# A change to a kernel

A Trainium2 kernel in raw Bass. Each change is traced through the code before it is run; then its result is given, and at the end why.

## The inputs

From the reference program:

~~~python
kernel_name = 'mk_adj_resnorm_d4_adj_r2_cb04d1'
~~~

The reference program's inputs, by name, type and shape:

~~~text
x: float32 [5000, 128]
adj: float32 [5000, 5000]
L0_gnn_h0: float32 [5000, 128]
L0_gnn_y: float32 [5000, 16]
L1_gnn_W1: float32 [64, 128]
L1_gnn_W2: float32 [64, 64]
L1_gnn_W3: float32 [64, 128]
L1_gnn_U1: float32 [2, 128, 128]
L1_gnn_U2: float32 [2, 128, 128]
L1_gnn_ln_g: float32 [128]
L1_gnn_ln_b: float32 [128]
L2_gnn_W: float32 [128, 128]
L2_gnn_a_l: float32 [4, 32]
L2_gnn_a_r: float32 [4, 32]
L2_gnn_bias: float32 [128]
L3_gnn_W: float32 [128, 128]
L3_gnn_a: float32 [256, 1]
L3_gnn_w_ih: float32 [384, 128]
L3_gnn_w_hh: float32 [384, 128]
L3_gnn_b_ih: float32 [384]
L3_gnn_b_hh: float32 [384]
~~~

## The kernel

This version passes the check below. Parts that the changes do not touch are left out, as marked.

~~~python
from contextlib import ExitStack
import concourse.bass as bass
from concourse import mybir
F32 = mybir.dt.float32
BF16 = mybir.dt.bfloat16
I32 = mybir.dt.int32
ALU = mybir.AluOpType
ACT = mybir.ActivationFunctionType
AX = mybir.AxisListType
N = 5000
F = 128
P = 125
NB = N // P
FA = F + 1
GC = 4
GW = GC * P
NG = NB // GC
PIECES = 5
PC = NB // PIECES
CLASSES = 16
ATT = 64
H = 4
D = F // H
DA = D + 1
# ... lines 25 to 30 left out
VW = NB * FA
VA, VB, VC, VD = 0, VW, 2 * VW, 3 * VW
XT = 4 * VW
KT = XT + N
EB = KT + N
RING = EB + 2 * N
SCR = RING + N
ARENA = SCR + N // 2
V2W = NB * H * DA
O2 = V2W
ERB = 2 * V2W
HB = ERB + H * N
HALF = N // 2
STEPS = [2.0 ** (8.0 / 2 ** k) for k in range(8)]
WINDOW = 24
# ... lines 46 to 53 left out
def gnn_kernel(nc, x, adj_tiles, adj_wide, h0, yT, w1T, w2T, w3T, u1T, u2T, ln_g, ln_b,
               g2_wT, a_l, a_r, bias2, g3_w, g3_a, w_ihT, w_hhT, b_ih, b_hh, x_saved, q_saved, att_saved, out):
    nat = lambda d: d.rearrange("(b p) f -> p b f", p=P)
    with ExitStack() as ctx:
        arena = ctx.enter_context(nc.sbuf_tensor("arena", [128, ARENA], F32))
        ident = ctx.enter_context(nc.sbuf_tensor("ident", [128, 128], F32))
        wt = ctx.enter_context(nc.sbuf_tensor("wt", [128, 2300], F32))
        turned = ctx.enter_context(nc.sbuf_tensor("turned", [P, 2, GW], F32))
        cols = ctx.enter_context(nc.sbuf_tensor("cols", [128, 416], F32))
        icols = ctx.enter_context(nc.sbuf_tensor("icols", [128, 8], I32))
        pair = ctx.enter_context(nc.sbuf_tensor("pair", [128, 2 * NB * H], F32))
# ... lines 65 to 70 stand in the diff
            return arena[0:P, at:at + NB * width].rearrange("p (b f) -> p b f", b=NB)
        def per_row(col, width=F):
            return col.broadcast_to([P, NB, width])
        def spread(row):
            return row.unsqueeze(1).broadcast_to([P, NB, F])
        def layer_norm(v, y, sq, stat, s_var, s_std, n):
# ... lines 77 to 81 left out
            v.tensor_tensor(y, y, per_row(mean), ALU.subtract)
# ... lines 83 to 90 left out
            v.reciprocal(var, var)
            v.drain()
            v.tensor_tensor(y, y, per_row(var), ALU.mult)
# ... lines 94 to 96 left out
        s_filled = ctx.enter_context(nc.semaphore("bank_filled"))
        s_emptied = ctx.enter_context(nc.semaphore("bank_emptied"))
        banks = {"used": 0}
        stat = cols[0:P, 0:2 * NB]
        recip = cols[0:P, 80:80 + NB * H]
        el = cols[0:P, 240:240 + NB * H]
        with nc.semaphore("s_zero") as s_zero, nc.semaphore("s_x") as s_x, nc.semaphore("s_id") as s_id, \
                nc.Block() as block:
            @block.gpsimd
            def _(g):
                g.memset(ident[:, :], 0.0).then_inc(s_zero, 1)
                g.wait_ge(s_zero, 1)
                g.affine_select(out=ident[:, :], in_=ident[:, :], compare_op=ALU.not_equal, fill=1.0,
                                base=0, pattern=[[-1, 128]], channel_multiplier=1).then_inc(s_id, 1)
# ... lines 111 to 118 stand in the diff
                sp.dma_start(wt[0:128, 192:448].rearrange("p (s f) -> p s f", s=2),
                             u1T.rearrange("s k f -> k s f")).then_inc(s_x, 16)
                sp.dma_start(wt[0:128, 448:704].rearrange("p (s f) -> p s f", s=2),
                             u2T.rearrange("s k f -> k s f")).then_inc(s_x, 16)
                sp.dma_start(wt[0:P, 704:832], ln_g.broadcast_to([P, F])).then_inc(s_x, 16)
# ... lines 124 to 129 stand in the diff
                v.memset(nodes(VA, FA)[:, :, F:FA], 1.0)
                v.memset(cols[:, :], 0.0)
                v.drain()
        with ExitStack() as c0:
            sem = lambda n: c0.enter_context(nc.semaphore("l0_" + n))
            SLOTS, QUAD = 5, 4
# ... lines 136 to 138 left out
            loaded = [sem(f"loaded{q}") for q in range(SLOTS)]
            s_gram, s_weights, s_abs, s_added = sem("gram"), sem("weights"), sem("abs"), sem("added")
            s_agg, s_norm, s_agg_kept, s_norm_kept = sem("agg"), sem("norm"), sem("agg_kept"), sem("norm_kept")
            ring = rows(EB, SLOTS * QW, 128)
            quad = lambda q: ring[0:P, (q % SLOTS) * QW:(q % SLOTS + 1) * QW]
            mags = lambda q: rows(VD + (q % 2) * QW, QW)
            mag_sum = lambda s: rows(VB + (s % 2) * QW, QW)
            gram = lambda k: ps[0:P, k, 0:GW]
            agg, norm = lambda s: ps[0:F, 4 + s % 2, 0:GW], lambda s: ps[0:P, 6 + s % 2, 0:GC]
            labels = lambda k: arena[32 * k:32 * k + CLASSES, XT:XT + N]
            block = c0.enter_context(nc.Block())
            @block.sync
            def _(sp):
                for q in range(QUADS):
                    s, i = divmod(q, PER)
                    if q >= SLOTS:
                        sp.wait_ge(s_agg, q - SLOTS + 1)
                        sp.wait_ge(s_abs, q - SLOTS + 1)
                    sp.dma_start(ring[:, (q % SLOTS) * QW:(q % SLOTS + 1) * QW],
                                 adj_wide[s * 128:(s + 1) * 128, i * QW:(i + 1) * QW])\
                      .then_inc(loaded[q % SLOTS], 16)
            @block.tensor
            def _(pe):
# ... lines 162 to 169 left out
                def aggregate(q):
# ... lines 171 to 174 left out
                    for k in range(QUAD):
                        c = i * QUAD + k
                        mm = pe.matmul(agg(s), nodes(VA, FA)[:, c, 0:F], quad(q)[:, k * GW:(k + 1) * GW],
                                       start=(c == 0), stop=(c == NB - 1))
                    mm.then_inc(s_agg, 1)
                def sum_weights(s):
# ... lines 181 to 183 left out
                    for c in range(GC):
                        for k in range(QUAD):
                            at = k * GW + c * P
                            mm = pe.matmul(norm(s)[:, c:c + 1], mag_sum(s)[:, at:at + P],
# ... lines 188 to 198 left out
            def _(v):
                def weights(q):
                    v.wait_ge(loaded[q % SLOTS], 16 * (q // SLOTS + 1))
# ... lines 202 to 222 left out
            def _(a):
                def keep(s):
                    a.wait_ge(s_agg, (s + 1) * PER)
                    a.activation(rows(KT + s * GW, GW, F), agg(s), ACT.Copy).then_inc(s_agg_kept, 1)
                    a.wait_ge(s_norm, s + 1)
                    a.activation(stat[:, s * GC:(s + 1) * GC], norm(s), ACT.Copy).then_inc(s_norm_kept, 1)
# ... lines 229 to 236 left out
        with nc.semaphore("l0_back") as s_back, nc.semaphore("l0_copied") as s_copied, nc.Block() as block:
            @block.tensor
            def _(pe):
                for g in range(NG):
                    if g >= 2:
                        pe.wait_ge(s_copied, g - 1)
                    for c in range(GC):
                        o = (g * GC + c) * P
                        mm = pe.transpose(ps[0:P, g % 2, c * F:(c + 1) * F], rows(KT + o, P, F), ident[:, :])
                    mm.then_inc(s_back, 1)
            @block.scalar
            def _(a):
                for g in range(NG):
                    a.wait_ge(s_back, g + 1)
# ... lines 251 to 259 stand in the diff
                def _(v):
                    prepare(v)
                    layer_norm(v, y, nodes(scratch_at, F), stat, s_var, s_std, 1)
                    v.memset(nodes(target, FA)[:, :, F:FA], 1.0)
                    v.drain().then_inc(s_done, 1)
                @block.scalar
                def _(a):
                    a.wait_ge(s_var, 1)
                    a.activation(stat[:, NB:2 * NB], stat[:, NB:2 * NB], ACT.Sqrt).then_inc(s_std, 1)
# ... lines 269 to 279 stand in the diff
            v.drain()
            v.tensor_scalar(norm, norm, 0.9, None, ALU.mult)
            v.drain()
            v.tensor_tensor(agg, agg, per_row(norm), ALU.mult)
            v.drain()
            v.tensor_tensor(x0, x0, agg, ALU.add)
            v.tensor_scalar(h, h, 0.1, None, ALU.mult)
            v.drain()
# ... lines 288 to 297 stand in the diff
                        if g >= 2:
                            pe.wait_ge(s_emptied, past + g - 1)
                        for c in range(GC):
                            mm = pe.transpose(ps[0:F, g % 2, c * P:(c + 1) * P],
                                              nodes(src, width)[:, g * GC + c, 0:F], ident[0:P, 0:P])
                        mm.then_inc(s_filled, 1)
                @block.scalar
                def _(a):
                    for g in range(NG):
                        a.wait_ge(s_filled, past + g + 1)
                        a.activation(rows(dst + g * GW, GW, F), ps[0:F, g % 2, 0:GW], ACT.Copy)\
                         .then_inc(s_emptied, 1)
        def keys_at(g):
            half = ATT * (g % 2)
            return arena[half:half + ATT, KT + g // 2 * GW:KT + (g // 2 + 1) * GW]
        def queries_at(g):
            half, at = ATT * (g % 2), KT + N // 2 + g // 2 * GW
            return arena[half:half + ATT, at:at + GW]
        def keys_and_queries(name):
            with nc.semaphore(name + "_p") as s_p, nc.semaphore(name + "_v") as s_v, \
                    nc.semaphore(name + "_q") as s_q, nc.Block() as block:
                half_q = rows(SCR, GW, ATT)
                @block.tensor
                def _(pe):
                    for g in range(NG):
                        xs = rows(XT + g * GW, GW, F)
                        if g:
                            pe.wait_ge(s_v, 3 * g)
                        pe.matmul(ps[0:ATT, 0, 0:GW], wt[0:F, 64:128], xs, start=True, stop=True)
                        pe.matmul(ps[0:ATT, 1, 0:GW], wt[0:F, 0:64], xs, start=True, stop=True)\
                          .then_inc(s_p, 1)
                        pe.wait_ge(s_v, 3 * g + 2)
                        pe.matmul(ps[0:ATT, 2, 0:GW], wt[0:ATT, 128:192], half_q, start=True, stop=True)\
                          .then_inc(s_q, 1)
                @block.scalar
                def _(a):
                    for g in range(NG):
                        a.wait_ge(s_p, g + 1)
                        a.activation(keys_at(g), ps[0:ATT, 0, 0:GW], ACT.Copy)\
                         .then_inc(s_v, 1)
                        a.activation(half_q, ps[0:ATT, 1, 0:GW], ACT.Copy).then_inc(s_v, 1)
                        a.wait_ge(s_q, g + 1)
                        a.activation(queries_at(g), ps[0:ATT, 2, 0:GW], ACT.Copy).then_inc(s_v, 1)
        own_queries = arena[0:P, EB:EB + NB * (ATT + 2)].rearrange("p (b f) -> p b f", b=NB)
        places = rows(SCR, NB).bitcast(I32)
        def keys_and_arranged_queries(name):
            with ExitStack() as c3:
                sem = lambda n: c3.enter_context(nc.semaphore(f"{name}_{n}"))
                s_first, s_key, s_half, s_second = sem("first"), sem("key"), sem("half"), sem("second")
                s_own, s_step, s_sum, s_ids, s_zero = sem("own"), sem("step"), sem("sum"), sem("ids"), sem("zero")
# ... lines 348 to 351 left out
                squares = arena[0:P, EB + N:EB + N + NB * ATT].rearrange("p (b f) -> p b f", b=NB)
                ones, above_diag = rows(RING, P), rows(RING + P, P)
                block = c3.enter_context(nc.Block())
                @block.gpsimd
                def _(gp):
                    gp.iota(numbers, pattern=[[P, NB]], base=0, channel_multiplier=1).then_inc(s_ids, 1)
                    gp.memset(above_diag, 1.0).then_inc(s_zero, 1)
                    gp.wait_ge(s_zero, 1)
                    gp.affine_select(out=above_diag, in_=above_diag, compare_op=ALU.is_gt, fill=0.0,
                                     base=0, pattern=[[1, P]], channel_multiplier=-1).then_inc(s_ids, 1)
                    gp.memset(ones, 1.0).then_inc(s_ids, 1)
                    gp.wait_ge(s_ids, 3)
# ... lines 364 to 445 left out
        def attention_step(name, v_attend, raw_attend, steps, rounds, span, spreads=(), arranged=False):
            with ExitStack() as c1:
                sem = lambda n: c1.enter_context(nc.semaphore(f"{name}_{n}"))
# ... lines 449 to 451 left out
                s_turn, s_taken, s_used, s_out = sem("turn"), sem("taken"), sem("used"), sem("out")
                if arranged:
# ... lines 454 to 456 left out
                if spreads:
                    loaded = [sem(f"loaded{q}") for q in range(PIECES)]
# ... lines 459 to 464 left out
                ring = rows(RING, N)
                work = [rows(EB, N), rows(EB + N, N), rows(XT, N)]
                query = [[wt[half:half + ATT, at:at + P] for half in (0, ATT)] for at in (960, 1085, 1210)]
                CANDS = 8 * N // span
# ... lines 469 to 476 left out
                sums = wt[0:P, 2124:2125 + WINDOW]
# ... lines 478 to 483 left out
                rank, equal = (rows(at, HALF // 2).bitcast(mybir.dt.int16) for at in (SCR, SCR + HALF // 2))
# ... lines 485 to 490 left out
                spread_from, spread_to = (VA, VC), (VC, VA)
                block = c1.enter_context(nc.Block())
                @block.sync
                def _(sp):
                    def adjacency(n):
                        r = n % NB
                        for q in range(PIECES):
                            if n:
                                sp.wait_ge(s_spread, (n - 1) * PIECES + q + 1)
                            sp.dma_start(ring[:, q * 1000:(q + 1) * 1000],
                                         adj_tiles[r * P:(r + 1) * P, q * 1000:(q + 1) * 1000])\
                              .then_inc(loaded[q], 16)
                    def chosen_rows(b):
                        if b == 0:
                            sp.wait_ge(s_placed, 16 * NB)
                        if b >= DEPTH:
                            sp.wait_ge(s_query_turned, b - DEPTH + 1)
# ... lines 508 to 513 stand in the diff
                    if arranged:
                        for b in range(DEPTH):
                            chosen_rows(b)
# ... lines 517 to 519 left out
                    for b in range(NB):
                        if arranged and b + DEPTH < NB:
# ... lines 522 to 525 left out
                if arranged:
                    @block.gpsimd
                    def _(gp):
# ... lines 529 to 537 left out
                        def scatter(b):
                            k = b % DEPTH
                            gp.wait_ge(s_ids, b + 1)
                            gp.wait_ge(s_out, b + 2)
                            gp.indirect_dma_start(out=att_saved, out_offset=bass.IndirectOffsetOnAxis(ap=row_ids[0:P, k:k + 1], axis=0),
# ... lines 543 to 551 left out
                def _(pe):
# ... lines 553 to 558 left out
                    def turn(b, g):
                        pe.wait_ge(s_taken, b * NG + g + 1)
                        for c in range(GC):
                            j = (g * GC + c) * P
# ... lines 563 to 565 left out
                    def multiply(b, g):
                        pe.wait_ge(s_taken, b * NG + g + 3)
                        for c in range(GC):
                            j = g * GC + c
# ... lines 570 to 572 left out
                    def attend(b):
                        pe.wait_ge(s_kept, b + 1)
                        pe.wait_ge(s_out, b + 1)
# ... lines 576 to 580 left out
                    def diffuse(n):
# ... lines 582 to 587 left out
                        for q in range(PIECES):
                            pe.wait_ge(loaded[q], 16 * n + 16)
# ... lines 590 to 596 left out
                    def turn_query(b):
                        pe.wait_ge(chosen_in[b % DEPTH], 16 * (b // DEPTH) + 16)
                        if b >= 3:
                            pe.wait_ge(s_out, b - 2)
# ... lines 601 to 626 left out
                def _(a):
                    a.sem_inc(s_copied, NG)
                    a.sem_inc(s_taken, 2)
                    a.sem_inc(s_out, 1)
# ... lines 631 to 649 left out
                    def take(b):
# ... lines 651 to 657 left out
                        a.activation(nodes(raw_attend, FA)[:, b:b + 1, :], acc_attend.unsqueeze(1),
                                     ACT.Copy).then_inc(s_out, 1)
# ... lines 660 to 688 left out
                def _(v):
# ... lines 690 to 692 left out
                    lo, hi = small[:, 2:3], small[:, 3:4]
# ... lines 694 to 846 left out
                    def candidates_up_to_hi(w, cand):
                        for half in range(2):
# ... lines 849 to 852 left out
                            for c in range(HALF // span):
                                at = 8 * (half * HALF // span + c)
# ... lines 855 to 936 left out
                    def keep(par):
# ... lines 938 to 945 left out
                        with v.If(ties > 0):
                            at = 8 if rounds > 1 else 0
# ... lines 948 to 951 left out
                    def step(b, u, tag, then, more_blocks=True, hinted=True):
# ... lines 953 to 970 left out
                        with on_vector(opened):
                            mass_above(cand, windows, hi, base)
# ... lines 973 to 980 left out
                        then.enter_context(on_vector(plain))
                        keep(u)
                        v.drain().then_inc(s_kept, 1)
                    def scale_spread():
                        raw, degree = nodes(VC, FA), stat[:, 0:NB]
                        v.wait_ge(s_diff_kept, NB)
                        v.tensor_copy(degree.unsqueeze(2), raw[:, :, F:FA])
                        v.drain()
                        v.reciprocal(degree, degree)
                        v.drain()
                        v.tensor_tensor(raw[:, :, 0:F], raw[:, :, 0:F], per_row(degree), ALU.mult)
# ... lines 992 to 1016 left out
                    with ExitStack() as then:
                        for b in range(straight + ROUNDS * ROUND, NB):
# ... lines 1019 to 1025 stand in the diff
                    for g in range(NG):
                        if g >= 2:
                            pe.wait_ge(s_a, g - 1)
                        for c in range(GC):
                            o = (g * GC + c) * P
                            z = ps[0:P, g % 2, c * F:(c + 1) * F]
                            for n, (at, weights) in enumerate(terms):
                                mm = pe.matmul(z, rows(at + o, P, F), wt[0:F, weights:weights + F],
                                               start=(n == 0), stop=(n == len(terms) - 1))
# ... lines 1035 to 1044 stand in the diff
                @block.vector
                def _(v):
                    body(v)
        def copy_stage(name, pairs):
            with nc.semaphore(name + "_c") as s_c, nc.Block() as block:
                @block.sync
                def _(sp):
# ... lines 1052 to 1069 stand in the diff
            keys_and_queries("l1q0")
            attention_step("s0", VA, VB, STEPS[0:6], 1, 2 * P)
            normalise(VB)
# ... lines 1073 to 1086 stand in the diff
                    y = nodes(VB, FA)[:, :, 0:F]
                    layer_norm(v, y, nodes(VD, F), stat, s_var, s_std, 1)
                    v.tensor_tensor(y, y, spread(wt[0:P, 704:832]), ALU.mult)
                    v.drain()
                    v.tensor_tensor(y, y, spread(wt[0:P, 832:960]), ALU.add)
                    v.drain()
                @block.scalar
                def _(a):
                    a.wait_ge(s_var, 1)
                    a.activation(stat[:, NB:2 * NB], stat[:, NB:2 * NB], ACT.Sqrt).then_inc(s_std, 1)
            finish_layer("l1f", lambda v: (v.tensor_tensor(
                nodes(VA, FA)[:, :, 0:F], nodes(VB, FA)[:, :, 0:F], nodes(VC, FA)[:, :, 0:F], ALU.add),
                v.drain()), VD, VA)
        def shift_terms(name, heads, width, values):
            with nc.semaphore(name + "_v") as s_v, nc.semaphore(name + "_t") as s_t, \
                    nc.semaphore(name + "_e") as s_e, nc.Block() as block:
                n = NB * heads
                per_head = cols[0:P, 400:400 + heads]
                highest = cols[0:heads, 404:405]
# ... lines 1106 to 1110 left out
                def _(v):
# ... lines 1112 to 1121 left out
                    v.tensor_tensor(by_node, by_node, top.unsqueeze(1).broadcast_to([P, NB, heads]), ALU.subtract)
# ... lines 1123 to 1128 left out
                    v.tensor_tensor(split, split,
                                    lift.rearrange("p (b h) -> p b h", h=heads).unsqueeze(3)
                                        .broadcast_to([P, NB, heads, width]), ALU.mult)
                    v.drain()
                @block.tensor
                def _(pe):
                    pe.wait_ge(s_v, 1)
                    pe.transpose(ps[0:heads, 0, 0:P], per_head, ident[0:P, 0:P]).then_inc(s_t, 1)
                    pe.wait_ge(s_v, 2)
                    pe.matmul(ps[0:P, 1, 0:heads], ONES[0:heads, :], diagonal, start=True, stop=True)\
                      .then_inc(s_t, 1)
                @block.scalar
                def _(a):
                    a.wait_ge(s_v, 3)
                    a.activation(reach, reach, ACT.Exp)
                    a.activation(lift, lift, ACT.Exp).then_inc(s_e, 1)
        def source_rows(name, heads, weights, hT, dst):
            with nc.semaphore(name + "_m") as s_m, nc.semaphore(name + "_e") as s_e, nc.Block() as block:
                @block.tensor
                def _(pe):
                    for n in range(heads * NG):
                        if n >= 4:
                            pe.wait_ge(s_e, n - 3)
                        g = n % NG
                        pe.matmul(ps[0:P, n % 4, 0:GW], weights(n // NG), rows(hT + g * GW, GW, F),
                                  start=True, stop=True).then_inc(s_m, 1)
                @block.scalar
                def _(a):
                    for n in range(heads * NG):
                        h = n // NG
                        a.wait_ge(s_m, n + 1)
                        a.activation(rows(dst + n * GW, GW), ps[0:P, n % 4, 0:GW], ACT.Relu,
                                     bias=cols[0:P, 412 + h:413 + h]).then_inc(s_e, 1)
                        if n % NG == NG - 1:
                            a.wait_ge(s_e, n + 1)
                            a.activation(rows(dst + h * N, N), rows(dst + h * N, N), ACT.Exp, scale=SLOPE - 1)
        def attend_l2():
            with ExitStack() as c2:
                sem = lambda n: c2.enter_context(nc.semaphore(f"l2_{n}"))
                SLOTS, WSLOTS, PASS = 3, 6, 2 * GW
                PAIRS = NB // 2
                loaded = [sem(f"loaded{q}") for q in range(SLOTS)]
                s_looped, s_open, s_weight = sem("looped"), sem("open"), sem("weight")
                s_used, s_kept, s_back, s_out = sem("used"), sem("kept"), sem("back"), sem("out")
# ... lines 1173 to 1177 left out
                sums = rows(HB + 15 * PASS, 2 * PASS, 128)
# ... lines 1179 to 1184 left out
                def _(sp):
                    for n in range(5 * PAIRS):
                        r, k = divmod(n, PAIRS)
                        if n >= SLOTS:
                            sp.wait_ge(s_open, n - SLOTS + 1)
                        for g in range(2):
                            sp.dma_start(slot(n)[:, g, :, :].rearrange("p c w -> p (c w)"),
                                         adj_wide[(2 * r + g) * 128:(2 * r + g + 1) * 128,
                                                  2 * k * GW:(2 * k + 2) * GW]).then_inc(loaded[n % SLOTS], 16)
                @block.gpsimd
                def _(gp):
                    for n in range(5 * PAIRS):
                        r, k = divmod(n, PAIRS)
                        for c in (2 * k, 2 * k + 1):
                            if c // 8 != r:
                                continue
                            at = (c % 4) * P
                            own = slot(n)[0:P, (c % 8) // 4, c % 2, at:at + P]
                            gp.wait_ge(loaded[n % SLOTS], 32 * (n // SLOTS + 1))
                            gp.tensor_tensor(own, own, ident[0:P, 0:P], ALU.add).then_inc(s_looped, 1)
                @block.scalar
                def _(a):
                    def open_entries(n):
                        a.wait_ge(loaded[n % SLOTS], 32 * (n // SLOTS + 1))
# ... lines 1209 to 1213 left out
                    def keep_pass(r):
                        for q in range(4):
# ... lines 1216 to 1218 left out
                            a.activation(sums[:, q * GW:(q + 1) * GW], ps[:, q, 0:GW], ACT.Copy).then_inc(s_kept, 1)
                    def keep_nodes(r):
                        for q in range(4):
# ... lines 1222 to 1224 left out
                            a.activation(out_view[:, b:b + GC, 2 * pr:2 * pr + 2, :],
                                         ps[0:P, 4 + q, :].rearrange("p (c t f) -> p c t f", c=GC, t=2)[:, :, :, 0:DA],
                                         ACT.Copy).then_inc(s_out, 1)
# ... lines 1228 to 1251 left out
                def _(pe):
                    def weigh(r, c, pr):
                        m = (r * NB + c) * H + 2 * pr
                        pe.wait_ge(s_weight, m + 2)
                        for g in range(2):
# ... lines 1257 to 1259 left out
                            for t in range(2):
                                at = (c * H + 2 * pr + t) * DA
# ... lines 1262 to 1265 left out
                    def turn_back(r):
                        for q in range(4):
                            pe.wait_ge(s_kept, 4 * r + q + 1)
                            if r:
                                pe.wait_ge(s_out, 4 * (r - 1) + q + 1)
# ... lines 1271 to 1281 left out
        def attend_l3(v_at, src_at, out_at):
            with ExitStack() as c2:
                sem = lambda n: c2.enter_context(nc.semaphore(f"l3_{n}"))
                SLOTS, WSLOTS = 6, 8
                PAIRS = NB // 2
                loaded = [sem(f"loaded{q}") for q in range(SLOTS)]
# ... lines 1288 to 1294 left out
                def _(sp):
                    for n in range(NG * PAIRS):
                        g, k = divmod(n, PAIRS)
                        if n >= SLOTS:
                            sp.wait_ge(s_open, n - SLOTS + 1)
                        sp.dma_start(slot(n), adj_wide[g * 128:(g + 1) * 128, 2 * k * GW:(2 * k + 2) * GW])\
                          .then_inc(loaded[n % SLOTS], 16)
                @block.scalar
                def _(a):
                    def keep(g):
                        a.wait_ge(s_used, (g + 1) * NB)
                        a.activation(nodes(out_at, FA)[:, g * GC:(g + 1) * GC, :], acc(g), ACT.Copy).then_inc(s_kept, 1)
                    for n in range(NG * PAIRS):
                        g, k = divmod(n, PAIRS)
                        a.wait_ge(loaded[n % SLOTS], 16 * (n // SLOTS + 1))
# ... lines 1310 to 1328 left out
                def _(pe):
                    for m in range(NG * NB):
                        g, c = divmod(m, NB)
                        pe.wait_ge(s_weight, m + 1)
                        if c == 0 and g >= 2:
                            pe.wait_ge(s_kept, g - 1)
                        for k in range(GC):
                            mm = pe.matmul(acc(g)[:, k, :], weight(m)[:, k * P:(k + 1) * P],
                                           nodes(v_at, FA)[:, c, :], start=(c == 0), stop=(c == NB - 1))
                        mm.then_inc(s_used, 1)
        def sum_of_values(name, v_at, dst):
            with nc.semaphore(name + "_z") as s_z, nc.semaphore(name + "_m") as s_m, nc.Block() as block:
                @block.vector
                def _(v):
                    v.memset(ONES, 1.0).then_inc(s_z, 1)
                @block.tensor
                def _(pe):
                    pe.wait_ge(s_z, 1)
                    for b in range(NB):
                        mm = pe.matmul(ps[0:P, 0, 0:F], ONES, nodes(v_at, FA)[:, b, 0:F],
                                       start=(b == 0), stop=(b == NB - 1))
                    mm.then_inc(s_m, 1)
                @block.scalar
                def _(a):
                    a.wait_ge(s_m, 1)
                    a.activation(dst, ps[0:P, 0, 0:F], ACT.Copy)
        def divide_by_degree(at, totals, scratch_at):
            def body(v):
                lone, r = recip[:, 0:NB], recip[:, NB:2 * NB]
                t, extra = nodes(at, FA)[:, :, 0:F], nodes(scratch_at, F)
                v.tensor_copy(r.unsqueeze(2), nodes(at, FA)[:, :, F:FA])
# ... lines 1360 to 1362 left out
                v.scalar_tensor_tensor(out=r, in0=lone, scalar=float(N), in1=r, op0=ALU.mult, op1=ALU.add)
                v.tensor_tensor(extra, spread(totals), per_row(lone), ALU.mult)
                v.drain()
                v.reciprocal(r, r)
                v.tensor_tensor(t, t, extra, ALU.add)
                v.drain()
                v.tensor_tensor(t, t, per_row(r), ALU.mult)
                v.drain()
            vector_stage(body)
        def linear_stage(jobs):
            past = banks["used"]
            banks["used"] += len(jobs)
            with nc.Block() as block:
                @block.tensor
                def _(pe):
                    for n, (products, _) in enumerate(jobs):
                        if n >= 4:
                            pe.wait_ge(s_emptied, past + n - 3)
                        for bank_part, lhsT, rhs, start, stop in products:
                            mm = pe.matmul(bank_part(ps[:, n % 4, :]), lhsT, rhs, start=start, stop=stop)
                        mm.then_inc(s_filled, 1)
                @block.scalar
                def _(a):
                    for n, (_, copies) in enumerate(jobs):
                        a.wait_ge(s_filled, past + n + 1)
                        for dst, bank_part in copies:
                            cp = a.activation(dst, bank_part(ps[:, n % 4, :]), ACT.Copy)
                        cp.then_inc(s_emptied, 1)
        def in_bank(parts, lo, hi):
            return lambda bank: bank[0:parts, lo:hi]
        def blockwise(src_T, weights, dst):
            return [([(in_bank(P, c * F, (c + 1) * F), rows(src_T + (g * GC + c) * P, P, F), weights, True, True)
                      for c in range(GC)], [dst(g)]) for g in range(NG)]
        if STOP >= 2:
            XS, XST, HT = VB, EB, EB + N
            W2, AR, B2, AL = wt[0:F, 0:128], wt[0:P, 128:256], wt[0:P, 256:384], 384
            al_col = wt[0:F, 900:901]
            with nc.semaphore("l2_w") as s_w, nc.semaphore("l2_s") as s_s, nc.semaphore("l2_d") as s_d, \
                    nc.Block() as block:
                @block.sync
                def _(sp):
                    sp.dma_start(W2, g2_wT).then_inc(s_w, 16)
                    sp.dma_start(AR, a_r.broadcast_to([P, F])).then_inc(s_w, 16)
# ... lines 1406 to 1411 stand in the diff
                @block.vector
                def _(v):
                    v.memset(wt[0:F, AL:AL + 4 * P], 0.0)
# ... lines 1415 to 1427 left out
                    v.reciprocal(down, down)
# ... lines 1429 to 1432 left out
                    v.reciprocal(norms, norms)
# ... lines 1434 to 1436 left out
                    v.tensor_tensor(xs, xv, per_row(up), ALU.mult)
# ... lines 1438 to 1443 left out
                def _(a):
                    a.wait_ge(s_d, 1)
                    a.activation(norms, norms, ACT.Sqrt).then_inc(s_s, 1)
                    a.wait_ge(s_d, 2)
                    a.activation(up, up, ACT.Ln).then_inc(s_s, 1)
            transposed(XS, F, XST)
            v2 = nodes(0, H * DA)
            linear_stage(blockwise(XST, W2, lambda g: (
                v2[:, g * GC:(g + 1) * GC, :].rearrange("p c (h d) -> p c h d", h=H)[:, :, :, 0:D],
                lambda bank: bank[0:P, :].rearrange("p (c h d) -> p c h d", c=GC, h=H)))
                + [([(in_bank(F, 0, GW), W2, rows(XST + g * GW, GW, F), True, True)],
                    [(rows(HT + g * GW, GW, F), in_bank(F, 0, GW))]) for g in range(NG)])
            def reached_logits(v):
                heads_of = v2.rearrange("p b (h d) -> p b h d", h=H)
                v.memset(heads_of[:, :, :, D:DA], 1.0)
                prod = nodes(ERB, F)
                for h in range(H):
                    v.tensor_tensor(prod[:, :, h * D:(h + 1) * D], heads_of[:, :, h, 0:D],
                                    AR[:, h * D:(h + 1) * D].unsqueeze(1).broadcast_to([P, NB, D]), ALU.mult)
                v.drain()
                v.tensor_reduce(el.rearrange("p (b h) -> p b h", h=H),
                                prod.rearrange("p b (h d) -> p b h d", h=H), AX.X, ALU.add)
                v.drain()
            vector_stage(reached_logits)
# ... lines 1468 to 1476 stand in the diff
                def _(v):
                    o4 = nodes(O2, H * DA).rearrange("p b (h d) -> p b h d", h=H)
                    r4 = recip.rearrange("p (b h) -> p b h", h=H)
                    v.tensor_copy(r4.unsqueeze(3), o4[:, :, :, D:DA])
                    v.drain()
                    v.reciprocal(recip, recip)
# ... lines 1483 to 1503 left out
                    v.reciprocal(norms, norms)
                    v.drain()
                    v.tensor_tensor(norms, norms, act_n, ALU.mult)
# ... lines 1507 to 1512 stand in the diff
                def _(a):
                    a.wait_ge(s_v, 1)
                    a.activation(t2, y, ACT.Tanh, scale=0.5).then_inc(s_a, 1)
                    a.wait_ge(s_v, 2)
                    a.activation(norms, norms, ACT.Sqrt).then_inc(s_a, 1)
                    a.wait_ge(s_v, 3)
                    a.activation(act_n, norms, ACT.Tanh).then_inc(s_a, 1)
            finish_layer("l2f", lambda v: None, Y, VA)
        if STOP >= 3:
            V3, SRC, O3, XT3, WHT, HPT = VB, VC, VD, XT, EB + N, KT
            W3, A2, A1, WIH, WHH, BG = wt[0:F, 0:128], wt[0:P, 128:256], wt[0:F, 256:256 + P], 384, 768, 1152
            a1_col = wt[0:F, 2000:2001]
            with nc.semaphore("l3_w") as s_w, nc.Block() as block:
                @block.sync
                def _(sp):
                    loads = [(W3, g3_w), (A2, g3_a[F:2 * F, :].rearrange("f o -> o f").broadcast_to([P, F])),
                             (a1_col, g3_a[0:F, :]), (wt[0:F, WIH:WIH + 3 * F], w_ihT),
                             (wt[0:F, WHH:WHH + 3 * F], w_hhT),
                             (wt[0:P, BG:BG + 3 * F], b_ih.broadcast_to([P, 3 * F])),
                             (rows(HB, 3 * F), b_hh.broadcast_to([P, 3 * F]))]
                    for dst, src in loads:
                        sp.dma_start(dst, src).then_inc(s_w, 16)
                    sp.wait_ge(s_w, 16 * len(loads))
                @block.vector
                def _(v):
                    v.wait_ge(s_w, 16 * 7)
                    v.tensor_copy(A1, a1_col.broadcast_to([F, P]))
                    v.tensor_copy(wt[0:P, BG + 3 * F:BG + 4 * F], rows(HB + 2 * F, F))
                    v.tensor_tensor(wt[0:P, BG:BG + 2 * F], wt[0:P, BG:BG + 2 * F], rows(HB, 2 * F), ALU.add)
                    v.drain()
            transposed(VA, FA, XT3)
            linear_stage(blockwise(XT3, W3, lambda g: (
                nodes(V3, FA)[:, g * GC:(g + 1) * GC, 0:F],
                lambda bank: bank[0:P, :].rearrange("p (c f) -> p c f", c=GC)))
                + [([(in_bank(F, 0, GW), W3, rows(XT3 + g * GW, GW, F), True, True)],
                    [(rows(WHT + g * GW, GW, F), in_bank(F, 0, GW))]) for g in range(NG)])
            def reached_logits3(v):
                v.memset(nodes(V3, FA)[:, :, F:FA], 1.0)
                v.tensor_tensor(nodes(VD, F), nodes(V3, FA)[:, :, 0:F], spread(A2), ALU.mult)
                v.drain()
                v.tensor_reduce(el[:, 0:NB], nodes(VD, F), AX.X, ALU.add)
# ... lines 1554 to 1559 left out
            divide_by_degree(O3, TOTALS, EB)
            transposed(O3, FA, HPT)
            RZ, IN, HN, T3 = VB, VB + 2 * NB * F, EB, EB + NB * F
# ... lines 1563 to 1573 left out
            with nc.semaphore("l3_v") as s_v, nc.semaphore("l3_a") as s_a, nc.Block() as block:
                rz, i_n, h_n = nodes(RZ, 2 * F), nodes(IN, F), nodes(HN, F)
                xv = nodes(VA, FA)[:, :, 0:F]
                bias = lambda k, n=1: wt[0:P, BG + k * F:BG + (k + n) * F].unsqueeze(1).broadcast_to([P, NB, n * F])
# ... lines 1578 to 1598 left out
                @block.scalar
                def _(a):
                    a.wait_ge(s_v, 1)
# ... lines 1602 to 1609 stand in the diff
    import concourse.bacc as _bacc
    from concourse import mybir as _mybir
    from concourse.bass_utils import run_bass_kernel_spmd as _run
    i = {k: _np.asarray(v) for k, v in inputs.items()}
    adj, x, h0 = i["adj"][::-1, ::-1], i["x"][::-1], i["L0_gnn_h0"][::-1]
    tiles = adj.reshape(NB, P, NB, P).transpose(0, 3, 2, 1).reshape(N, N)
# ... lines 1616 to 1618 left out
    laid = {
        "x": x, "adj_tiles": tiles, "adj_wide": wide, "h0": h0, "yT": i["L0_gnn_y"][::-1].T,
# ... lines 1621 to 1634 left out
    args.append(nc.dram_tensor("x_saved", (N, F), F32, kind="Internal").ap())
    args.append(nc.dram_tensor("q_saved", (N, ATT + 1), F32, kind="Internal").ap())
    args.append(nc.dram_tensor("att_saved", (N, FA), F32, kind="Internal").ap())
    args.append(nc.dram_tensor("out_dram", (N, F), F32, kind="ExternalOutput").ap())
    gnn_kernel(nc, *args)
    return _run(nc, [arrays], core_ids=[0]).results[0]["out_dram"][::-1]
~~~

## The check

Each version is built for the chip and then run in the instruction-level simulator with its race detector on. The run must end, and the outputs must be finite and agree with the reference within bounds. A version can fail by a data race, a semaphore race, a deadlock, NaN or inf, wrong values, a read of memory that it has not written, or a refusal by the build. The simulator fills memory that was never written with NaN and refuses most reads of bytes that still belong to an earlier tile.

## Change 1, to the kernel above

~~~diff
--- before.py
+++ after.py
@@ -65,6 +65,11 @@
         chosen = ctx.enter_context(nc.sbuf_tensor("chosen", [128, DEPTH, ATT + 2], F32))
         row_ids = ctx.enter_context(nc.sbuf_tensor("row_ids", [128, 4], I32))
         ps = ctx.enter_context(nc.psum_tensor("ps", [128, 8, 512], F32))
+        def load_by_parts(sp, dst, src, semaphore):
+            for lo, hi in ((0, 112), (112, P)):
+                sp.dma_start(dst[lo:hi], src[lo:hi]).then_inc(semaphore, 16)
+        s_h0, s_saved, s_restored, s_attended, s_stored = (ctx.enter_context(nc.semaphore("x_" + n)) for n in (
+            "h0", "saved", "restored", "attended", "stored"))
         def rows(at, width, parts=P):
             return arena[0:parts, at:at + width]
         def nodes(at, width):
@@ -111,8 +116,7 @@
                 g.wait_ge(s_id, 1)
             @block.sync
             def _(sp):
-                sp.dma_start(nodes(VA, FA)[:, :, 0:F], nat(x)).then_inc(s_x, 16)
-                sp.dma_start(nodes(VC, FA)[:, :, 0:F], nat(h0)).then_inc(s_x, 16)
+                load_by_parts(sp, nodes(VA, FA)[:, :, 0:F], nat(x), s_x)
                 sp.dma_start(wt[0:128, 0:64], w1T).then_inc(s_x, 16)
                 sp.dma_start(wt[0:128, 64:128], w3T).then_inc(s_x, 16)
                 sp.dma_start(wt[0:64, 128:192], w2T).then_inc(s_x, 16)
@@ -124,6 +128,7 @@
                 sp.dma_start(wt[0:P, 832:960], ln_b.broadcast_to([P, F])).then_inc(s_x, 16)
                 for k in range(4):
                     sp.dma_start(arena[32 * k:32 * k + CLASSES, XT:XT + N], yT).then_inc(s_x, 16)
+                load_by_parts(sp, nodes(VC, FA)[:, :, 0:F], nat(h0), s_h0)
                 sp.wait_ge(s_x, 208)
             @block.vector
             def _(v):
@@ -251,9 +256,9 @@
                     a.activation(nodes(VB, FA)[:, g * GC:(g + 1) * GC, 0:F],
                                  ps[0:P, g % 2, :].rearrange("p (c f) -> p c f", c=GC), ACT.Copy)\
                      .then_inc(s_copied, 1)
-        def finish_layer(name, prepare, scratch_at, target):
+        def finish_layer(name, prepare, scratch_at, target, goes_to=None):
             with nc.semaphore(name + "_var") as s_var, nc.semaphore(name + "_std") as s_std, \
-                    nc.semaphore(name + "_done") as s_done, nc.semaphore(name + "_out") as s_out, \
+                    nc.semaphore(name + "_done") as s_done, \
                     nc.Block() as block:
                 y = nodes(target, FA)[:, :, 0:F]
                 @block.vector
@@ -269,11 +274,15 @@
                 @block.sync
                 def _(sp):
                     sp.wait_ge(s_done, 1)
-                    sp.dma_start(nat(x_saved), y).then_inc(s_out, 16)
-                    sp.wait_ge(s_out, 16)
+                    if goes_to is None:
+                        load_by_parts(sp, nat(x_saved), y, s_saved)
+                    else:
+                        load_by_parts(sp, nat(goes_to), y, s_stored)
+                        sp.wait_ge(s_stored, 32)
         def residual0(v):
             norm = stat[:, 0:NB]
             agg, x0, h = (nodes(at, FA)[:, :, 0:F] for at in (VB, VA, VC))
+            v.wait_ge(s_h0, 32)
             v.tensor_scalar(norm, norm, 1e-12, None, ALU.max)
             v.drain()
             v.reciprocal(norm, norm)
@@ -288,10 +297,14 @@
             v.tensor_tensor(x0, x0, h, ALU.add)
             v.drain()
         finish_layer("l0", residual0, VD, VA)
-        def transposed(src, width, dst):
+        def transposed(src, width, dst, meanwhile=None):
             past = banks["used"]
             banks["used"] += NG
             with nc.Block() as block:
+                if meanwhile:
+                    @block.sync
+                    def _(sp):
+                        meanwhile(sp)
                 @block.tensor
                 def _(pe):
                     for g in range(NG):
@@ -508,6 +521,8 @@
                             sp.wait_ge(s_ids, b - DEPTH + 1)
                         sp.dma_start(chosen[0:P, b % DEPTH, 0:ATT + 1], q_saved[b * P:(b + 1) * P, :])\
                           .then_inc(chosen_in[b % DEPTH], 16)
+                    if not arranged:
+                        sp.wait_ge(s_saved, 32)
                     if spreads:
                         for n in range(ahead_of_logits):
                             adjacency(n)
@@ -1019,7 +1034,7 @@
                             step(b, b % DEPTH, f"block{b}", then, more_blocks=b + 1 < NB)
                         v.br(name + "_over")
                     nc.switch_bb(name + "_over")
-        def mix_in(name, h_at, terms):
+        def mix_in(name, out_at, h_at, terms):
             with nc.semaphore(name + "_m") as s_m, nc.semaphore(name + "_a") as s_a, nc.Block() as block:
                 @block.tensor
                 def _(pe):
@@ -1035,10 +1050,11 @@
                         mm.then_inc(s_m, 1)
                 @block.vector
                 def _(v):
+                    v.wait_ge(s_restored, 32)
                     for g in range(NG):
                         v.wait_ge(s_m, g + 1)
-                        hs = nodes(h_at, FA)[:, g * GC:(g + 1) * GC, 0:F]
-                        v.tensor_tensor(hs, hs, ps[0:P, g % 2, :].rearrange("p (c f) -> p c f", c=GC),
+                        hs, sums = (nodes(at, FA)[:, g * GC:(g + 1) * GC, 0:F] for at in (h_at, out_at))
+                        v.tensor_tensor(sums, hs, ps[0:P, g % 2, :].rearrange("p (c f) -> p c f", c=GC),
                                         ALU.add).then_inc(s_a, 1)
         def vector_stage(body):
             with nc.Block() as block:
@@ -1052,18 +1068,19 @@
                     for dst, src in pairs:
                         sp.dma_start(dst, src).then_inc(s_c, 16)
                     sp.wait_ge(s_c, 16 * len(pairs))
-        def normalise(*ats):
+        def normalise(at, loaded=None):
             def body(v):
-                for at in ats:
-                    r = recip[:, 0:NB]
-                    v.tensor_copy(r.unsqueeze(2), nodes(at, FA)[:, :, F:FA])
-                    v.drain()
-                    v.reciprocal(r, r)
-                    v.drain()
-                    t = nodes(at, FA)[:, :, 0:F]
-                    v.tensor_tensor(t, t, per_row(r), ALU.mult)
-                    v.memset(nodes(at, FA)[:, :, F:FA], 1.0)
-                    v.drain()
+                if loaded is not None:
+                    v.wait_ge(loaded, 32)
+                r = recip[:, 0:NB]
+                v.tensor_copy(r.unsqueeze(2), nodes(at, FA)[:, :, F:FA])
+                v.drain()
+                v.reciprocal(r, r)
+                v.drain()
+                t = nodes(at, FA)[:, :, 0:F]
+                v.tensor_tensor(t, t, per_row(r), ALU.mult)
+                v.memset(nodes(at, FA)[:, :, F:FA], 1.0)
+                v.drain()
             vector_stage(body)
         if STOP >= 1:
             transposed(VA, FA, XT)
@@ -1073,14 +1090,14 @@
             transposed(VB, FA, XT)
             keys_and_arranged_queries("l1q1")
             attention_step("s1", VB, VD, STEPS[0:7], WINDOW // 8, P, SPREADS, True)
-            copy_stage("l1o", [(nodes(VD, FA), att_saved.rearrange("(b p) f -> p b f", p=P))])
-            normalise(VD, VA)
-            transposed(VC, FA, KT)
-            transposed(VB, FA, XT)
+            transposed(VC, FA, KT, lambda sp: load_by_parts(
+                sp, nodes(VD, FA), att_saved.rearrange("(b p) f -> p b f", p=P), s_attended))
+            transposed(VB, FA, XT, lambda sp: load_by_parts(sp, nodes(VC, FA)[:, :, 0:F], nat(x_saved), s_restored))
+            normalise(VA)
             transposed(VA, FA, EB)
+            normalise(VD, loaded=s_attended)
             transposed(VD, FA, EB + N)
-            copy_stage("l1b", [(nodes(VB, FA)[:, :, 0:F], nat(x_saved)), (nodes(VC, FA)[:, :, 0:F], nat(x_saved))])
-            mix_in("l1m", VB, [(KT, 192), (XT, 448), (EB, 192 + F), (EB + N, 448 + F)])
+            mix_in("l1m", VB, VC, [(KT, 192), (XT, 448), (EB, 192 + F), (EB + N, 448 + F)])
             with nc.semaphore("l1_var") as s_var, nc.semaphore("l1_std") as s_std, nc.Block() as block:
                 @block.vector
                 def _(v):
@@ -1406,6 +1423,7 @@
                     sp.dma_start(B2, bias2.broadcast_to([P, F])).then_inc(s_w, 16)
                     sp.dma_start(al_col, a_l.rearrange("o f -> f o")).then_inc(s_w, 16)
                     sp.wait_ge(s_w, 64)
+                    sp.wait_ge(s_saved, 64)
                 norms, arg, up, down = (recip[:, k * NB:(k + 1) * NB] for k in range(4))
                 xv = nodes(VA, FA)[:, :, 0:F]
                 xs = nodes(XS, F)
@@ -1468,9 +1486,11 @@
             shift_terms("l2s", H, V2W // (NB * H), v2)
             source_rows("l2r", H, lambda h: wt[0:F, AL + h * P:AL + (h + 1) * P], HT, ERB)
             attend_l2()
-            copy_stage("l2b", [(nodes(ERB + 2 * NB * F, F), nat(x_saved))])
             Y, T2, X2 = ERB, ERB + NB * F, ERB + 2 * NB * F
             with nc.semaphore("l2_v") as s_v, nc.semaphore("l2_a") as s_a, nc.Block() as block:
+                @block.sync
+                def _(sp):
+                    load_by_parts(sp, nodes(X2, F), nat(x_saved), s_restored)
                 y, t2 = nodes(Y, F), nodes(T2, F)
                 norms, act_n = recip[:, 0:NB], stat[:, 0:NB]
                 @block.vector
@@ -1507,6 +1527,7 @@
                     v.drain()
                     v.tensor_tensor(y, y, per_row(norms), ALU.mult)
                     v.drain()
+                    v.wait_ge(s_restored, 64)
                     v.tensor_tensor(nodes(VA, FA)[:, :, 0:F], y, nodes(X2, F), ALU.add)
                     v.drain()
                 @block.scalar
@@ -1602,8 +1623,7 @@
                     a.activation(rz, rz, ACT.Tanh, scale=0.5).then_inc(s_a, 1)
                     a.wait_ge(s_v, 2)
                     a.activation(i_n, i_n, ACT.Tanh).then_inc(s_a, 1)
-            finish_layer("l3f", lambda v: None, T3, VA)
-        copy_stage("end", [(nat(out), nodes(VA, FA)[:, :, 0:F])])
+            finish_layer("l3f", lambda v: None, T3, VA, out)
 STOP = 3
 def kernel(**inputs):
     import numpy as _np
~~~

### Trace

1. The hunks, in order.
 - Setup: helper `load_by_parts`, two DMAs over partitions 0..112 and 112..125, +16 each; five kernel-long semaphores (h0, saved, restored, attended, stored).
 - First load: x goes in two parts on `s_x`; h0 into VC moves to the end, on `s_h0`.
 - `finish_layer`: loses `s_out` and its wait; saves VA to `x_saved` on `s_saved`, or to `goes_to` on `s_stored` with a wait for 32.
 - `residual0`: vector waits `s_h0` 32.
 - `transposed`: optional sync body `meanwhile`.
 - `attention_step`: sync waits `s_saved` 32 if not arranged.
 - `mix_in`: separate output and input, waits `s_restored` 32.
 - `normalise`: one buffer, optional wait.
 - Layer 1 tail: reordered; copy stages become background loads into VD and VC.
 - `l2_w`: sync waits `s_saved` 64.
 - Layer 2: X2 loads in the background, vector waits `s_restored` 64.
 - `l3f` stores straight to `out`; the end copy goes.

2. The `s_x` count. Before: x, h0, three w, two u, two ln, four yT make 13 DMAs, 208. After: x counts 2, h0 counts 0, the rest 11, so 13 and 208 again. The constant is right.

3. Can the late h0 load collide with layer 0? VC is 10320..15480. Layer 0 uses mags at VD (2 × 2000), mag_sum at VB (4000 of 5160), ring from EB, labels at XT, and KT. None falls in VC, which also had to keep h0 through layer 0 earlier. `v.wait_ge(s_h0, 32)` precedes every read of `h`, and 32 is the sum of both parts, so no partial count can meet it. Closed.

4. `load_by_parts` operands. `dst[lo:hi]` slices dim 0, the partitions, of a `p b f` view; the DRAM view from `nat` is sliced on the same p. The parts hold 112 and 13 rows, 125 in all, so nothing is missed. DMA reaches SBUF and DRAM only. Legal.

5. First save, `s_saved` 0 to 32. It reads VA 0:F after `s_done`, which follows `v.drain()`. Who may write VA while it runs? `transposed(VA, FA, XT)` reads VA; `keys_and_queries` writes KT, KT+N/2 and SCR; s0 has VA as values and VB as output. The s0 sync body then meets `sp.wait_ge(s_saved, 32)`. Only afterwards does s1 spread with `spread_from, spread_to = (VA, VC), (VC, VA)`. The restore from `x_saved` comes later still. This save is closed by that wait.

6. Layer 1 tail. `s_attended`: the load of VD runs beside `transposed(VC, FA, KT)`, which touches VC, KT and banks 0 and 1. The next reader of VD is `normalise(VD, loaded=s_attended)`, waiting for 32, both parts. The FA column comes with the load. The removed `copy_stage("l1o")` had its own wait; the vector wait takes its place.
 The scatters into `att_saved` end inside s1 in left-out lines, unchanged.

7. The restore into VC is issued in the block of `transposed(VB, FA, XT)`, after the block whose PE read VC; the last scalar copy there waits `s_filled`, so those reads are done. Nothing reads VC until `mix_in`, where `v.wait_ge(s_restored, 32)` stands first. The call `mix_in("l1m", VB, VC, ...)` gives out VB and h VC: VB = x + product. Afterwards VC still holds x, and `l1f` adds VB and VC. The values equal the old ones, where both buffers were loaded with x. VB's old contents were read by the transpose two stages earlier. The order of `normalise(VA)` before `transposed(VA, FA, EB)` is kept. Closed.

8. Second save, 32 to 64, by `l1f`, reading VA. In layer 2 `v2 = nodes(0, H * DA)` covers 0..5280, on top of VA. It is written by `linear_stage` after the `l2_w` block, whose sync ends on `sp.wait_ge(s_saved, 64)`. The vector work printed in that block reads VA through `xv`. X2 then reads a landed `x_saved`. Closed.

9. X2 at 10560 + 10240 = 20800, to 25920. Its load starts after `attend_l2`, disjoint from Y (10560..15680), T2 (15680..20800) and O2 (5280..10560). The vector waits `s_restored` 64: 32 earlier plus 32. Closed.

10. Third save. `finish_layer("l2f", lambda v: None, Y, VA)` has `goes_to` None, so it issues two more DMAs reading VA 0:F into `x_saved`, 64 to 96. Which line waits for 96? The name `s_saved` is new with this change, so all its uses stand in the diff: waits for 32 and 64 only. The old `sp.wait_ge(s_out, 16)` that held this block is gone.

11. Does layer 3 write VA? V3 is VB, SRC VC, O3 VD; RZ and IN cover 5160..20520; transposes write XT and KT. Up to the gates VA is only read. Then `finish_layer("l3f", lambda v: None, T3, VA, out)` runs `layer_norm` on `y = nodes(VA, FA)[:, :, 0:F]`, with `v.tensor_tensor(y, y, per_row(mean), ALU.subtract)` writing the very bytes the third save reads.

12. Does another line order the pair? The l3 weight loads on sync wait on `s_w`, a different semaphore, for their own seven DMAs. The Trainium skill (DMA page) says that completion is not FIFO per issuing engine, and that the ordering a kernel author has is the completion semaphore. It also says a semaphore write lands after earlier writes of that SDMA engine, so on the chip the later loads probably hide the hazard; that is not a wait on this DMA. Block ends do not stand in either: the old code put explicit waits before them, and steps 3 and 5 show DMAs meant to outlive blocks. The DMA's read and the vector's write stay unordered by any semaphore.

13. `l3f` itself: store after `s_done`, then `sp.wait_ge(s_stored, 32)`, both parts. The output lands before the end.

14. Weighing. Values, counts and shapes hold; no deadlock appears, as every awaited total is issued earlier. The one fault is the `l2f` save of VA against the `l3f` rewrite of VA, with no wait for 96. It is late enough that values would come out right, so the race detector is what should stop it. The remaining doubt is whether the detector credits later DMAs on the same queue. The forecast is a data race.

Verdict before the run: it fails with a data race (chance of passing: 24 in 100).

### Result

The version failed with a semaphore race.

~~~text
SemaphoreRace: The program ends on core 0 but no engine of the core is ordered after these semaphore increments. Wait for each on core 0 before the program ends (a plain Pool drain also waits for Pool's own DMAs):
  semaphore $101 x_saved: SP (I-48046) (incremented it to 96)
~~~

## Trying a fix

Step 10 found it: the message's `x_saved`, incremented by SP to 96, is `s_saved` after the `l2f` save, while the waits stop at 32 and 64. A wait for 96 on sync beside the layer 3 weight waits supplies the order, also ahead of the `l3f` rewrite of VA.

~~~diff
--- before.py
+++ after.py
@@ -1555,4 +1555,5 @@
                         sp.dma_start(dst, src).then_inc(s_w, 16)
                     sp.wait_ge(s_w, 16 * len(loads))
+                    sp.wait_ge(s_saved, 96)
                 @block.vector
                 def _(v):
~~~

Three saves of two parts at 16 each give exactly 96, all issued by sync before this wait, so it can neither pass early nor hang. The save still overlaps the weight loads, and it lands before the block that rewrites VA. The other new semaphores have waits for their full totals: 32 for h0, attended and stored, 64 for restored. What remains is a value check that the first message may have hidden. Chance of passing: 93 in 100.

The patched version passed the check.

The run confirms that one wait for 96 ends the refusal and that no value fault lay behind it; the patched version was not run on a chip. The patch cures the fault: the save lands before the layer 3 weight block ends. It gives up the save's overlap with the stages after that block. Nothing printed reads `x_saved` after `l2f`, so, unless a left-out line reads it, dropping that save would be another mend, which this run did not test.

## Why change 1 failed

The rule comes from the message: each DMA's semaphore increment must be ordered before the program ends. Before the change, `sp.wait_ge(s_out, 16)` held each save inside its own block.

On a chip the objection likely costs nothing (not run). By the DMA skill page, a semaphore write lands after every earlier write of its SDMA engine. The 112-row output store uses 16 engines, is issued later on the same queue and is awaited through `s_stored`.

The trace in hindsight. Step 10 reached the fault: "waits for 32 and 64 only". Step 13 then closed the end of the program on `sp.wait_ge(s_stored, 32)` alone and never asked whether the last save is awaited. That question gives the semaphore race.

Step 12 is wrong that the save's read of VA and the `l3f` write "stay unordered by any semaphore". Within one ring, a later packet's write comes after an earlier packet's read. The load of `W3` spans 128 partitions, so 16 engines, is issued after the save, and `v.wait_ge(s_w, 16 * 7)` awaits it before any layer 3 vector work. The step cited the rule about writes, whereas the save only reads VA. The message reports no data race. The patched version keeps the save, and its new wait orders it before that write as well. Step 14 builds on this: that pair is not "the one fault", and its forecast of a data race falls with it.

Step 7 miscounts: `transposed(VB, FA, XT)` does not stand "two stages earlier" than `mix_in`, since four calls lie between them; its conclusion holds.

To carry over. When a change moves a store's wait to later consumers through a shared semaphore, add up every call that increments it and find the wait for the final total, including the last call that has no consumer.
